# A change to a kernel

A Trainium2 kernel in Tile. Each change is traced through the code before it is run; then its result is given, and at the end why.

## The inputs

From the reference program:

~~~python
kernel_name = 'mk_decoder_postln_d1_seqx_r8_1e11f3'
~~~

The reference program's inputs, by name, type and shape:

~~~text
x: float32 [32, 64, 256]
ctx_512: float32 [32, 64, 64]
L0_attn_memory: float32 [256, 128]
L0_attn_Wq: float32 [1024, 256]
L0_attn_Wk: float32 [1024, 128]
L0_attn_Wv: float32 [1024, 128]
L0_attn_Wo: float32 [256, 1024]
L0_attn_log_beta: float32 [8]
L0_attn_g_state: float32 [256]
L0_attn_b_state: float32 [256]
L0_attn_g_mem: float32 [128]
L0_attn_b_mem: float32 [128]
L0_xattn_Wq: float32 [2048, 256]
L0_xattn_w_kc_q: float32 [16, 128, 192]
L0_xattn_w_kc_kv: float32 [16, 128, 64]
L0_xattn_W_qr: float32 [16, 192, 64]
L0_xattn_W_kr: float32 [16, 64, 64]
L0_xattn_Wo: float32 [256, 2048]
L0_ffn_weight: float32 [256, 256]
L0_ffn_scale_weight: float32 [256]
L0_ffn_bias: float32 [256]
~~~

## The kernel

This version passes the check below.

~~~python
from contextlib import ExitStack
import numpy as np
import concourse.bass as bass
import concourse.tile as tile
from concourse import mybir
from concourse.masks import make_identity
from concourse._compat import with_exitstack
F32 = mybir.dt.float32
AF = mybir.ActivationFunctionType
ALU = mybir.AluOpType
AX = mybir.AxisListType
PSUM = bass.MemoryType.PSUM
P = 128
NT = 2048
D = 256
NPAIR = NT // (2 * P)
H = 8
N = 256
MD = 128
STEPS = 3
NEWTON = 7
XG = 8
DC = 64
EPS = 1e-5
TOP = 8
NS = D + H
SLACK = 1e-3
STREAMS = 3
GUESS = (-0.472, 2.806)
@with_exitstack
def decoder_kernel(ctx: ExitStack, tc: tile.TileContext, t: dict, out: bass.AP):
    nc = tc.nc
    const = ctx.enter_context(tc.tile_pool(name="const", bufs=1))
    ps_s = ctx.enter_context(tc.tile_pool(name="ps_s", bufs=3, space=PSUM))
    ps_t = ctx.enter_context(tc.tile_pool(name="ps_t", bufs=2, space=PSUM))
    ps_m = ctx.enter_context(tc.tile_pool(name="ps_m", bufs=2, space=PSUM))
    ps_o = ctx.enter_context(tc.tile_pool(name="ps_o", bufs=1, space=PSUM))
    nc.scalar.add_instruction(
        mybir.InstLoadActFuncSet(
            name=nc.get_next_instruction_name(), engine=mybir.EngineType.Activation, ins=[], outs=[], act_func_set_id=6
        )
    )
    ident = const.tile([P, P], F32, name="ident")
    make_identity(nc, ident)
    eps = const.tile([P, 1], F32, name="eps")
    nc.gpsimd.memset(eps, EPS)
    one = const.tile([P, 1], F32, name="one")
    nc.gpsimd.memset(one, 1.0)
    first = const.tile([P, 2 * H, TOP], F32, name="first")
    nc.gpsimd.memset(first, 1.0)
    nc.gpsimd.memset(first[:, :, 0:1], 0.0)
    inv_k = const.tile([P, 1, TOP], F32, name="inv_k")
    rsq_k = const.tile([P, 1, TOP], F32, name="rsq_k")
    for k in range(TOP):
        nc.gpsimd.memset(inv_k[:, :, k : k + 1], 1.0 / (k + 1))
        nc.gpsimd.memset(rsq_k[:, :, k : k + 1], float(1.0 / np.sqrt(k + 1)))
    WK = const.tile([P, 2, H, N], F32, name="WK")
    VK = const.tile([P, 2, H, N], F32, name="VK")
    VO = const.tile([P, 2, H, NS], F32, name="VO")
    B = const.tile([P, 2, XG * P], F32, name="B")
    C = const.tile([P, XG, D], F32, name="C")
    fw = const.tile([P, 2, D], F32, name="fw")
    fb = const.tile([P, D], F32, name="fb")
    gb = const.tile([P, 2, 2], F32, name="gb")
    kvr = const.tile([P, NT // P, DC], F32, name="kvr")
    sums = const.tile([P, NPAIR, STEPS, 2, H], F32, name="sums")
    small = ctx.enter_context(tc.tile_pool(name="small", bufs=4))
    def ln_apply(dst, x2, n):
        st = small.tile([P, 2, 6], F32, tag="ln_st", name="ln_st")
        mv = small.tile([P, 2, 2], F32, tag="ln_mv", name="ln_mv")
        rs = small.tile([P, 2], F32, tag="ln_rs", name="ln_rs")
        tt = small.tile([P, 2], F32, tag="ln_tt", name="ln_tt")
        for j in range(n):
            nc.vector.bn_stats(st[:, j, :], x2[:, j, :])
            nc.vector.bn_aggr(mv[:, j, :], st[:, j, :])
        var = mv[:, 0:n, 1]
        rs, tt = rs[:, 0:n], tt[:, 0:n]
        nc.scalar.activation(rs, var, AF.Ln, bias=eps)
        nc.scalar.activation(rs, rs, AF.Exp, scale=-0.5)
        nc.vector.scalar_tensor_tensor(tt, var, EPS, rs, ALU.add, ALU.mult)
        nc.vector.scalar_tensor_tensor(tt, tt, -0.5, rs, ALU.mult, ALU.mult)
        nc.vector.scalar_tensor_tensor(rs, tt, 1.5, rs, ALU.add, ALU.mult)
        for j in range(n):
            nc.vector.tensor_scalar(
                dst[:, j, :], x2[:, j, :], mv[:, j, 0:1], rs[:, j : j + 1], ALU.subtract, ALU.mult
            )
    with tc.tile_pool(name="aprep", bufs=1) as ap1, tc.tile_pool(name="aload", bufs=3) as ap3:
        mem = ap1.tile([P, 2, MD], F32, name="mem")
        nc.sync.dma_start(mem, t["memory"].rearrange("(c p) d -> p c d", p=P))
        gbm = ap1.tile([P, 2], F32, name="gbm")
        nc.sync.dma_start(gbm[:, 0:1], t["g_mem"].rearrange("(p o) -> p o", o=1))
        nc.sync.dma_start(gbm[:, 1:2], t["b_mem"].rearrange("(p o) -> p o", o=1))
        hb = ap1.tile([P, H], F32, name="hb")
        nc.sync.dma_start(hb, t["log_beta"].partition_broadcast(P))
        for c in range(2):
            nc.scalar.dma_start(gb[:, c, 0:1], t["g_state"][c * P : (c + 1) * P].rearrange("(p o) -> p o", o=1))
            nc.scalar.dma_start(gb[:, c, 1:2], t["b_state"][c * P : (c + 1) * P].rearrange("(p o) -> p o", o=1))
        nc.scalar.activation(hb, hb, AF.Exp)
        nc.vector.tensor_scalar_mul(hb, hb, 0.5)
        mz = ap1.tile([P, 2, MD], F32, name="mz")
        ln_apply(mz, mem, 2)
        mnT = ap1.tile([P, N], F32, name="mnT")
        pt = ps_t.tile([P, 4, P], F32, tag="pt", name="pt_mem")
        for c in range(2):
            nc.tensor.transpose(pt[:, c, :], mz[:, c, :], ident)
        nc.vector.tensor_scalar(
            mnT, pt[:, 0:2, :].rearrange("p c n -> p (c n)"), gbm[:, 0:1], gbm[:, 1:2], ALU.mult, ALU.add
        )
        nc.gpsimd.memset(VO[:, :, :, D:NS], 0.0)
        for h in range(H):
            nc.gpsimd.memset(VO[:, :, h, D + h : D + h + 1], 1.0)
            wqv = ap3.tile([P, D + MD], F32, tag="wqv", name=f"wqv{h}")
            wk = ap3.tile([P, MD], F32, tag="wk", name=f"wk{h}")
            wo = ap3.tile([P, D], F32, tag="wo", name=f"wo{h}")
            rows = slice(h * P, (h + 1) * P)
            nc.sync.dma_start(wqv[:, 0:D], t["Wq"][rows, :])
            nc.sync.dma_start(wk, t["Wk"][rows, :])
            nc.sync.dma_start(wqv[:, D : D + MD], t["Wv"][rows, :])
            nc.sync.dma_start(wo, t["WoT"][rows, :])
            pg = ps_s.tile([P, 512], F32, tag="ps", name=f"pg{h}")
            nc.tensor.matmul(pg[:, 0 : D + MD], wk, wqv, start=True, stop=True)
            gp = ap3.tile([P, D + MD], F32, tag="gp", name=f"gp{h}")
            nc.scalar.copy(gp, pg[:, 0 : D + MD])
            pr = ps_m.tile([P, 512], F32, tag="pm", name=f"pr{h}")
            nc.tensor.matmul(pr[:, 0:N], gp[:, D : D + MD], mnT, start=True, stop=True)
            nc.tensor.matmul(pr[:, N : N + D], wqv[:, D : D + MD], wo, start=True, stop=True)
            ru = ap3.tile([P, N + D], F32, tag="ru", name=f"ru{h}")
            nc.scalar.activation(ru[:, 0:N], pr[:, 0:N], AF.Copy, scale=hb[:, h : h + 1])
            nc.scalar.copy(ru[:, N : N + D], pr[:, N : N + D])
            pk = ps_s.tile([P, 2, N], F32, tag="ps", name=f"pk{h}")
            for c in range(2):
                nc.tensor.matmul(pk[:, c, :], gp[:, c * P : (c + 1) * P], mnT, start=True, stop=True)
            nc.vector.tensor_scalar_mul(WK[:, :, h, :], pk, hb[:, h : h + 1])
            for c in range(2):
                last = small.tile([P, 1], F32, tag="last", name="last")
                pv = ps_m.tile([P, 512], F32, tag="pm", name=f"pv{h}_{c}")
                nc.tensor.matmul(pv, mnT[:, c * P : (c + 1) * P], ru, start=True, stop=True)
                nc.scalar.activation(last, pv[:, N - 1 : N], AF.Identity, scale=-1.0, bias=one)
                nc.vector.tensor_scalar(VK[:, c, h, :], pv[:, 0:N], last, None, ALU.add)
                nc.scalar.copy(VO[:, c, h, 0:D], pv[:, N : N + D])
        cs = ap1.tile([P, 2, DC], F32, tag="cs", name="cs")
        kv = ap1.tile([P, NT // P, DC], F32, tag="kv", name="kv")
        nc.gpsimd.dma_start(cs, t["rope"])
        nc.gpsimd.dma_start(kv, t["kv"].rearrange("(i p) d -> p i d", p=P))
        nc.gpsimd.dma_start(fw, t["fwT"].rearrange("(c p) o -> p c o", p=P))
        fs = ap1.tile([P, D], F32, name="fs")
        nc.gpsimd.dma_start(fs, t["fscale"].partition_broadcast(P))
        nc.gpsimd.dma_start(fb, t["fbias"].partition_broadcast(P))
        for c in range(2):
            nc.gpsimd.tensor_mul(fw[:, c, :], fw[:, c, :], fs)
        half = DC // 2
        wide = [P, NT // P, half]
        rot = ap1.tile([P, NT // P, DC], F32, tag="rot", name="rot")
        for a, b in ((0, half), (half, 0)):
            nc.gpsimd.tensor_mul(
                rot[:, :, a : a + half],
                kv[:, :, b : b + half],
                cs[:, 1:2, a : a + half].to_broadcast(wide),
            )
        nc.gpsimd.tensor_mul(kvr, kv, cs[:, 0:1, :].to_broadcast([P, NT // P, DC]))
        nc.gpsimd.tensor_add(kvr, kvr, rot)
    xload = ctx.enter_context(tc.tile_pool(name="xload", bufs=1))
    xp = ctx.enter_context(tc.tile_pool(name="xp", bufs=STREAMS + 1))
    wk2 = ctx.enter_context(tc.tile_pool(name="wk2", bufs=2))
    c4 = ctx.enter_context(tc.tile_pool(name="c4", bufs=4))
    sp = ctx.enter_context(tc.tile_pool(name="sp", bufs=STREAMS * H + 3))
    wp = ctx.enter_context(tc.tile_pool(name="wp", bufs=4))
    rp = ctx.enter_context(tc.tile_pool(name="rp", bufs=4))
    tp = ctx.enter_context(tc.tile_pool(name="tp", bufs=STREAMS))
    def prepare():
        for g in range(XG):
            wq = xload.tile([P, 2, D], F32, tag="xwq", name=f"xwq{g}")
            wc = xload.tile([96, 2, 2, P], F32, tag="xwc", name=f"xwc{g}")
            wr = xload.tile([64, 2, 192], F32, tag="xwr", name=f"xwr{g}")
            wkr = xload.tile([64, 2, DC], F32, tag="xwkr", name=f"xwkr{g}")
            wkv = xload.tile([P, 2, DC], F32, tag="xwkv", name=f"xwkv{g}")
            wo = xload.tile([P, 2, D], F32, tag="xwo", name=f"xwo{g}")
            rows = slice(g * 2 * P, (g + 1) * 2 * P)
            nc.sync.dma_start(wr, t["W_qrT"][g])
            nc.sync.dma_start(wkr, t["W_krT"][g])
            nc.sync.dma_start(wc, t["w_kc_qT"][g])
            nc.sync.dma_start(wq, t["xWq"][rows, :].rearrange("(h k) i -> k h i", k=P))
            nc.sync.dma_start(wkv, t["w_kc_kv"][2 * g : 2 * g + 2].rearrange("h k d -> k h d"))
            nc.sync.dma_start(wo, t["xWoT"][rows, :].rearrange("(h k) o -> k h o", k=P))
            pe = ps_m.tile([P, 512], F32, tag="pm", name=f"pe{g}")
            for h in range(2):
                for c in range(2):
                    at = (2 * h + c) * DC
                    nc.tensor.matmul(
                        pe[0:96, at : at + DC], wr[:, h, c * 96 : (c + 1) * 96], wkr[:, h, :], start=True, stop=True
                    )
            e_sb = xload.tile([96, 4, DC], F32, tag="xe", name=f"xe{g}")
            nc.scalar.copy(e_sb, pe[0:96, 0 : 4 * DC].rearrange("p (a d) -> p a d", d=DC))
            pf = ps_m.tile([P, 512], F32, tag="pm", name=f"pf{g}")
            for h in range(2):
                for c in range(2):
                    nc.tensor.matmul(
                        pf[:, h * DC : (h + 1) * DC], wc[:, h, c, :], e_sb[:, 2 * h + c, :], start=(c == 0), stop=(c == 1)
                    )
            f_sb = xload.tile([P, 2, DC], F32, tag="xf", name=f"xf{g}")
            nc.scalar.copy(f_sb, pf[:, 0 : 2 * DC].rearrange("p (a d) -> p a d", d=DC))
            pb = ps_m.tile([P, 512], F32, tag="pm", name=f"pb{g}")
            for c in range(2):
                for h in range(2):
                    at = (2 * c + h) * DC
                    nc.tensor.matmul(
                        pb[:, at : at + DC], wq[:, h, c * P : (c + 1) * P], f_sb[:, h, :], start=True, stop=True
                    )
            nc.vector.tensor_copy(
                B[:, :, g * P : (g + 1) * P], pb[:, 0 : 2 * P].rearrange("p (c d) -> p c d", d=P)
            )
            pc = ps_m.tile([P, 512], F32, tag="pm", name=f"pc{g}")
            for h in range(2):
                nc.tensor.matmul(pc[h * DC : (h + 1) * DC, 0:D], wkv[:, h, :], wo[:, h, :], start=True, stop=True)
            nc.scalar.copy(C[:, g, :], pc[:, 0:D])
            yield 8
    ROWS = 2 * H
    def row(name):
        return small.tile([P, ROWS], F32, tag=name, name=name)
    def scores(top, at, operands):
        ps = ps_s.tile([P, 2, N], F32, tag="ps", name="ps")
        for k in range(2):
            left, right = operands(k)
            for c in range(2):
                nc.tensor.matmul(ps[:, k, :], left[:, c, :], right[:, c, :], start=(c == 0), stop=(c == 1))
        s = sp.tile([P, 2, N], F32, tag="s", name="s")
        nc.scalar.copy(s, ps)
        for k in range(2):
            nc.vector.max(top[:, at + k, :], s[:, k, :])
        return s
    def guess(top):
        x1 = top[:, :, 0:1]
        y = tp.tile([P, ROWS, TOP], F32, tag="t_y", name="t_y")
        nc.vector.tensor_tensor(y, top, x1.to_broadcast([P, ROWS, TOP]), ALU.subtract)
        y2 = tp.tile([P, ROWS, TOP], F32, tag="t_y2", name="t_y2")
        nc.vector.tensor_mul(y2, y, y)
        m = tp.tile([P, ROWS, TOP], F32, tag="t_m", name="t_m")
        flat = lambda a: a.rearrange("p r k -> p (r k)")
        nc.vector.tensor_tensor_scan(flat(m), flat(first), flat(y), 0.0, ALU.mult, ALU.add)
        q = tp.tile([P, ROWS, TOP], F32, tag="t_q", name="t_q")
        nc.vector.tensor_tensor_scan(flat(q), flat(first), flat(y2), 0.0, ALU.mult, ALU.add)
        yield 0.8
        c1 = y2
        nc.vector.tensor_tensor(c1, m, inv_k.to_broadcast([P, ROWS, TOP]), ALU.mult)
        nc.vector.tensor_mul(m, m, c1)
        nc.vector.tensor_sub(m, m, q)
        nc.vector.tensor_scalar(m, m, 1.0, 1e-12, ALU.add, ALU.max)
        nc.scalar.activation(m, m, AF.Ln)
        nc.scalar.activation(m, m, AF.Exp, scale=0.5)
        yield 1.6
        nc.vector.tensor_tensor(m, m, rsq_k.to_broadcast([P, ROWS, TOP]), ALU.mult)
        nc.vector.tensor_sub(m, c1, m)
        nc.vector.tensor_tensor(m, m, y, ALU.min)
        tau = small.tile([P, ROWS, 1], F32, tag="tau8", name="tau8")
        nc.vector.tensor_reduce(tau, m, AX.X, ALU.max)
        d = row("d8")
        nc.vector.tensor_sub(d, y[:, :, TOP - 1], tau[:, :, 0])
        e = row("e8")
        nc.vector.tensor_scalar(e, d, GUESS[1], GUESS[0], ALU.mult, ALU.add)
        nc.vector.scalar_tensor_tensor(e, e, 0.0, d, ALU.max, ALU.mult)
        a = row("a0")
        nc.vector.scalar_tensor_tensor(a, tau[:, :, 0], -1.0, e, ALU.mult, ALU.subtract)
        yield 1.6
        return a
    def evaluate(s, bias, st):
        for j in range(2):
            for hp in range(H // 2):
                r = rp.tile([P, N, 2], F32, tag="r", name="r")
                for k in range(2):
                    at = j * H + 2 * hp + k
                    nc.scalar.activation(r[:, :, k], s[j][hp][:, k, :], AF.Relu, bias=bias[:, at : at + 1])
                nc.vector.bn_stats(st[:, j * (H // 2) + hp, :], r.rearrange("p n k -> p (n k)"))
                yield 0.8
    def norm(st):
        mean, m2 = st[:, :, 1:5:3], st[:, :, 2:6:3]
        f = small.tile([P, ROWS // 2, 2], F32, tag="f", name="f")
        nc.vector.scalar_tensor_tensor(f, mean, float(N), mean, ALU.mult, ALU.mult)
        nc.vector.tensor_add(f, f, m2)
        return mean, f
    def pairs(a):
        return a.rearrange("p (a k) -> p a k", k=2)
    def slope(mean, f, a):
        g = row("g")
        nc.vector.tensor_mul(pairs(g), mean, pairs(a))
        nc.vector.reciprocal(g, g)
        nc.vector.tensor_mul(pairs(g), f, pairs(g))
        lf = row("lf")
        nc.scalar.activation(pairs(lf), f, AF.Ln)
        e = row("e")
        nc.vector.scalar_tensor_tensor(e, lf, -1.0 / (2 * N), g, ALU.mult, ALU.mult)
        return g, e
    def threshold(s, top):
        x1 = top[:, :, 0]
        a = yield from guess(top)
        b = row("b")
        nc.vector.tensor_sub(b, a, x1)
        st = small.tile([P, ROWS // 2, 6], F32, tag="st", name="st")
        yield from evaluate(s, b, st)
        mean, f = norm(st)
        g0, e0 = slope(mean, f, a)
        yield 0.7
        ex = row("ex")
        nc.scalar.activation(ex, e0, AF.Exp)
        a1 = row("a1")
        nc.vector.tensor_mul(a1, a, ex)
        b = row("b")
        nc.vector.tensor_sub(b, a1, x1)
        w = row("w")
        nc.vector.scalar_tensor_tensor(w, e0, 1e-20, g0, ALU.add, ALU.mult)
        nc.vector.reciprocal(w, w)
        yield 0.7
        st = small.tile([P, ROWS // 2, 6], F32, tag="st", name="st")
        yield from evaluate(s, b, st)
        mean, f = norm(st)
        g1, e1 = slope(mean, f, a1)
        yield 0.7
        c = row("c")
        nc.vector.tensor_sub(c, g0, g1)
        nc.vector.tensor_mul(c, c, w)
        nc.vector.scalar_tensor_tensor(c, c, 0.5, e1, ALU.mult, ALU.mult)
        nc.vector.tensor_scalar(c, c, 0.5, -0.5, ALU.min, ALU.max)
        nc.vector.scalar_tensor_tensor(c, c, 1.0, e1, ALU.subtract, ALU.mult)
        h = row("h")
        nc.vector.scalar_tensor_tensor(h, c, 0.5, c, ALU.mult, ALU.mult)
        nc.vector.tensor_sub(h, h, c)
        nc.vector.scalar_tensor_tensor(h, h, 1.0, a1, ALU.add, ALU.mult)
        b = row("b")
        nc.vector.tensor_sub(b, h, x1)
        yield 1.4
        return b
    def threshold_long(s, top):
        x1 = top[:, :, 0]
        b = row("b")
        nc.vector.tensor_scalar(b, x1, -1.0, 1.0, ALU.mult, ALU.add)
        for it in range(NEWTON):
            st = small.tile([P, ROWS // 2, 6], F32, tag="st", name="st")
            yield from evaluate(s, b, st)
            mean, f = norm(st)
            d = row("d")
            rm = row("rm")
            nc.vector.reciprocal(pairs(rm), mean)
            if it == NEWTON - 1:
                nc.vector.tensor_scalar(pairs(d), f, 1.0, 0.5, ALU.subtract, ALU.mult)
            else:
                nc.scalar.activation(pairs(d), f, AF.Ln)
                nc.scalar.activation(d, d, AF.Exp, scale=0.5)
                nc.vector.tensor_sub(pairs(d), f, pairs(d))
            nc.vector.scalar_tensor_tensor(d, d, -1.0 / N, rm, ALU.mult, ALU.mult)
            new = row("b")
            nc.vector.tensor_add(new, b, d)
            b = new
            yield 1.0
        return b
    def weights(s, b, at):
        wT = wp.tile([P, 2, 2, P], F32, tag="wT", name="wT")
        for k in range(2):
            nc.vector.tensor_scalar(s[:, k, :], s[:, k, :], b[:, at + k : at + k + 1], 0.0, ALU.add, ALU.max)
        pt = ps_t.tile([P, 4, P], F32, tag="pt", name="pt_w")
        for k in range(2):
            for c in range(2):
                nc.tensor.transpose(pt[:, 2 * k + c, :], s[:, k, c * P : (c + 1) * P], ident)
        nc.scalar.activation(wT.rearrange("p h c n -> p (h c) n"), pt, AF.Square)
        return wT
    def transpose_pair(x2, name):
        pt = ps_t.tile([P, 4, P], F32, tag="pt", name=name)
        for c in range(2):
            for j in range(2):
                nc.tensor.transpose(pt[:, 2 * c + j, :], x2[:, j, c * P : (c + 1) * P], ident)
        return pt.rearrange("p (c j) n -> p c (j n)", c=2)
    def cross_tile(i, j, xT, y):
        kvd = wk2.tile([P, 2, DC], F32, tag="kvd", name="kvd")
        nc.gpsimd.tensor_copy(kvd, kvr[:, i : i + 1, :].to_broadcast([P, 2, DC]))
        bd = wk2.tile([P, 2, P], F32, tag="bd", name="bd")
        nc.gpsimd.memset(bd, 0.0)
        pt = ps_t.tile([P, 4, P], F32, tag="pt", name="pt_kv")
        nc.tensor.transpose(pt[:, 0, :], kvd.rearrange("p a d -> p (a d)"), ident)
        for a in range(2):
            rows = slice(a * DC, (a + 1) * DC)
            nc.vector.tensor_copy(bd[rows, :, rows], pt[rows, 0, :].rearrange("p (b l) -> p b l", b=2))
        pt = ps_t.tile([P, 4, P], F32, tag="pt", name="pt_bd")
        for b in range(2):
            nc.tensor.transpose(pt[:, b, :], bd[:, b, :], ident)
        kvbd = wk2.tile([P, 2, P], F32, tag="kvbd", name="kvbd")
        nc.scalar.copy(kvbd, pt[:, 0:2, :])
        yT = c4.tile([P, XG, P], F32, tag="c4", name="yT")
        for g in range(2):
            ps = ps_m.tile([P, 4, P], F32, tag="pm", name="py")
            for k in range(4):
                at = (4 * g + k) * P
                for c in range(2):
                    nc.tensor.matmul(
                        ps[:, k, :], B[:, c, at : at + P], xT[:, c, j * P : (j + 1) * P], start=(c == 0), stop=(c == 1)
                    )
            nc.scalar.copy(yT[:, 4 * g : 4 * g + 4, :], ps)
        e = c4.tile([P, 2 * XG, DC], F32, tag="c4", name="e")
        for g in range(2):
            ps = ps_m.tile([P, 4, P], F32, tag="pm", name="px")
            for k in range(4):
                for b in range(2):
                    rows = slice(b * DC, (b + 1) * DC)
                    nc.tensor.matmul(
                        ps[rows, k, :],
                        yT[:, 4 * g + k, rows],
                        bd[:, b, :],
                        start=True,
                        stop=True,
                    )
            psv = ps.rearrange("p k (h l) -> p (k h) l", h=2)
            mx = small.tile([P, 8, 1], F32, tag="xmx", name="xmx")
            nc.vector.tensor_reduce(mx, psv, AX.X, ALU.max)
            nc.vector.tensor_tensor(e[:, 8 * g : 8 * g + 8, :], psv, mx.to_broadcast([P, 8, DC]), ALU.subtract)
        nc.scalar.activation(e, e, AF.Exp)
        sm = small.tile([P, 2 * XG, 1], F32, tag="xsm", name="xsm")
        nc.vector.tensor_reduce(sm, e, AX.X, ALU.add)
        nc.vector.reciprocal(sm, sm)
        nc.gpsimd.tensor_mul(e, e, sm.to_broadcast([P, 2 * XG, DC]))
        yield 6
        ef = e.rearrange("p h l -> p (h l)")
        eT = c4.tile([P, XG, P], F32, tag="c4", name="eT")
        for g in range(2):
            pt = ps_t.tile([P, 4, P], F32, tag="pt", name="pt_e")
            for k in range(4):
                at = (4 * g + k) * P
                nc.tensor.transpose(pt[:, k, :], ef[:, at : at + P], ident)
            nc.scalar.copy(eT[:, 4 * g : 4 * g + 4, :], pt)
        cT = c4.tile([P, XG, P], F32, tag="c4", name="cT")
        for b in range(2):
            cols = slice(b * DC, (b + 1) * DC)
            pc = ps_m.tile([P, XG, DC], F32, tag="pm", name="pctx")
            nc.tensor.matmul(pc, kvbd[:, b, :], eT[:, :, cols], start=True, stop=True)
            nc.vector.tensor_copy(cT[:, :, cols], pc)
        po = ps_m.tile([P, D], F32, tag="pm", name="po_x")
        for g in range(XG):
            nc.tensor.matmul(po, cT[:, g, :], C[:, g, :], start=(g == 0), stop=(g == XG - 1))
        nc.vector.tensor_add(y[:, j, :], po, y[:, j, :])
        yield 6
    xv = t["x"].rearrange("(q j p) d -> q p j d", j=2, p=P)
    ov = out.rearrange("(q j p) d -> q p j d", j=2, p=P)
    HP = H // 2
    ITEMS = [(j, hp) for j in range(2) for hp in range(HP)]
    def pair(q, find):
        y = xp.tile([P, 2, D], F32, tag="x", name=f"x{q}")
        nc.sync.dma_start(y, xv[q])
        z = wk2.tile([P, 2, D], F32, tag="z", name=f"z{q}")
        ln_apply(z, y, 2)
        pt = transpose_pair(z, f"pt_z{q}")
        zT = wk2.tile([P, 2, 2 * P], F32, tag="xT", name=f"zT{q}")
        for c in range(2):
            nc.vector.tensor_scalar(zT[:, c, :], pt[:, c, :], gb[:, c, 0:1], gb[:, c, 1:2], ALU.mult, ALU.add)
        yield 4
        s = [[None] * HP, [None] * HP]
        top = tp.tile([P, ROWS, TOP], F32, tag="top", name="top")
        for j, hp in ITEMS:
            s[j][hp] = scores(
                top, j * H + 2 * hp, lambda k: (zT[:, :, j * P : (j + 1) * P], WK[:, :, 2 * hp + k, :])
            )
            yield 1.8
        for step in range(STEPS):
            b = yield from find(s, top)
            top = tp.tile([P, ROWS, TOP], F32, tag="top", name="top")
            ready = []
            po = None
            for n in range(len(ITEMS) + 1):
                if n < len(ITEMS):
                    j, hp = ITEMS[n]
                    ready.append(weights(s[j][hp], b, j * H + 2 * hp))
                if n == 0:
                    continue
                j, hp = ITEMS[n - 1]
                wT = ready.pop(0)
                if step < STEPS - 1:
                    s[j][hp] = scores(top, j * H + 2 * hp, lambda k: (wT[:, k], VK[:, :, 2 * hp + k, :]))
                    nc.gpsimd.tensor_copy(sums[:, q, step, j, 2 * hp : 2 * hp + 2], s[j][hp][:, :, N - 1])
                else:
                    if hp == 0:
                        po = ps_o.tile([P, NS], F32, tag="po", name="po_a")
                    for k in range(2):
                        for c in range(2):
                            nc.tensor.matmul(
                                po,
                                wT[:, k, c, :],
                                VO[:, c, 2 * hp + k, :],
                                start=(hp == 0 and k == 0 and c == 0),
                                stop=(hp == HP - 1 and k == 1 and c == 1),
                            )
                    if hp == HP - 1:
                        nc.vector.tensor_add(y[:, j, :], po[:, 0:D], y[:, j, :])
                        nc.vector.tensor_copy(sums[:, q, step, j, :], po[:, D:NS])
                yield 2.2
        ln_apply(y, y, 2)
        yield 2
        pt = transpose_pair(y, f"pt_x1{q}")
        xT = wk2.tile([P, 2, 2 * P], F32, tag="xT", name=f"x1T{q}")
        nc.scalar.copy(xT, pt)
        yield 2
        for j in range(2):
            yield from cross_tile(2 * q + j, j, xT, y)
        ln_apply(y, y, 2)
        yield 2
        pt = transpose_pair(y, f"pt_x2{q}")
        xT = wk2.tile([P, 2, 2 * P], F32, tag="xT", name=f"x2T{q}")
        nc.scalar.copy(xT, pt)
        for j in range(2):
            nc.gpsimd.tensor_add(y[:, j, :], y[:, j, :], fb)
            po = ps_m.tile([P, D], F32, tag="pm", name="po_f")
            for c in range(2):
                nc.tensor.matmul(po, xT[:, c, j * P : (j + 1) * P], fw[:, c, :], start=(c == 0), stop=(c == 1))
            nc.vector.tensor_add(y[:, j, :], po, y[:, j, :])
        o = wk2.tile([P, 2, D], F32, tag="z", name=f"o{q}")
        ln_apply(o, y, 2)
        nc.sync.dma_start(ov[q], o)
        yield 4
    def run(find, others):
        queue = list(range(NPAIR))
        running = [[18.0 * i, i, pair(queue.pop(0), find)] for i in range(STREAMS)]
        running += [[0.0, STREAMS + i, g] for i, g in enumerate(others)]
        while running:
            turn = min(running)
            try:
                turn[0] += next(turn[2])
            except StopIteration:
                if queue and turn[1] < STREAMS:
                    turn[2] = pair(queue.pop(0), find)
                else:
                    running.remove(turn)
    run(threshold, [prepare()])
    flat = sums.rearrange("p q s j h -> p (q s j h)")
    far = tp.tile([P, NPAIR * STEPS * ROWS], F32, tag="far", name="far", bufs=1)
    good = small.tile([P, 1], F32, tag="good", name="good")
    nc.vector.tensor_scalar(far, flat, 1.0 - SLACK, None, ALU.is_ge)
    nc.vector.scalar_tensor_tensor(far, flat, 1.0 + SLACK, far, ALU.is_le, ALU.mult)
    nc.vector.tensor_reduce(good, far, AX.X, ALU.add)
    pn = ps_m.tile([1, 1], F32, tag="pm", name="pn")
    nc.tensor.matmul(pn, good, one, start=True, stop=True)
    off = small.tile([1, 1], mybir.dt.int32, tag="off", name="off")
    nc.vector.tensor_scalar(off, pn, P * NPAIR * STEPS * ROWS - 0.5, None, ALU.is_le)
    again = nc.values_load(off[0:1, 0:1], min_val=0, max_val=1, skip_runtime_bounds_check_because="a comparison's result")
    with tc.If(again > 0):
        run(threshold_long, [])
def _arrays(a):
    f = np.ascontiguousarray
    xg = XG
    inv = (1.0 / np.float32(10000.0) ** (np.arange(0, DC, 2, dtype=np.float32) / np.float32(DC))).astype(np.float32)
    ang = np.arange(64, dtype=np.float32)[:, None] * inv[None, :]
    cos = np.repeat(np.cos(ang), 2, axis=-1)
    sin = np.repeat(np.sin(ang), 2, axis=-1)
    sin = np.concatenate([-sin[:, : DC // 2], sin[:, DC // 2 :]], axis=-1)
    rope = np.tile(np.stack([cos, sin], axis=1), (2, 1, 1)).astype(np.float32)
    return {
        "x": f(a["x"]).reshape(NT, D),
        "kv": f(a["ctx_512"]).reshape(NT, DC),
        "memory": f(a["L0_attn_memory"]),
        "Wq": f(a["L0_attn_Wq"]),
        "Wk": f(a["L0_attn_Wk"]),
        "Wv": f(a["L0_attn_Wv"]),
        "WoT": f(a["L0_attn_Wo"].T),
        "log_beta": f(a["L0_attn_log_beta"]),
        "g_state": f(a["L0_attn_g_state"]),
        "b_state": f(a["L0_attn_b_state"]),
        "g_mem": f(a["L0_attn_g_mem"]),
        "b_mem": f(a["L0_attn_b_mem"]),
        "xWq": f(a["L0_xattn_Wq"]),
        "w_kc_qT": f(a["L0_xattn_w_kc_q"].reshape(xg, 2, P, 2, 96).transpose(0, 4, 1, 3, 2)),
        "w_kc_kv": f(a["L0_xattn_w_kc_kv"]),
        "W_qrT": f(a["L0_xattn_W_qr"].reshape(xg, 2, 192, DC).transpose(0, 3, 1, 2)),
        "W_krT": f(a["L0_xattn_W_kr"].reshape(xg, 2, DC, DC).transpose(0, 3, 1, 2)),
        "xWoT": f(a["L0_xattn_Wo"].T),
        "fwT": f(a["L0_ffn_weight"].T),
        "fscale": f(a["L0_ffn_scale_weight"]),
        "fbias": f(a["L0_ffn_bias"]),
        "rope": f(rope),
    }
def kernel(**inputs):
    import concourse.bacc as _bacc
    from concourse.bass_utils import run_bass_kernel_spmd as _run
    nc = _bacc.Bacc("TRN2", target_bir_lowering=False, num_devices=1)
    arrays, args = {}, {}
    for name, a in _arrays({k: np.asarray(v) for k, v in inputs.items()}).items():
        arrays[f"in_{name}_dram"] = a
        args[name] = nc.dram_tensor(f"in_{name}_dram", a.shape, mybir.dt.from_np(a.dtype), kind="ExternalInput").ap()
    out = nc.dram_tensor("out_0_dram", (NT, D), F32, kind="ExternalOutput").ap()
    with tile.TileContext(nc) as tc:
        decoder_kernel(tc, args, out)
    r = _run(nc, [arrays], core_ids=[0])
    return np.asarray(r.results[0]["out_0_dram"]).reshape(32, 64, D)
~~~

## The check

Each version is built for the chip and then run in the instruction-level simulator with its race detector on. The run must end, and the outputs must be finite and agree with the reference within bounds. A version can fail by a data race, a semaphore race, a deadlock, NaN or inf, wrong values, a read of memory that it has not written, or a refusal by the build. The simulator fills memory that was never written with NaN and refuses most reads of bytes that still belong to an earlier tile. Tile gives a tile its slot at its first write; tiles of one tag take their slots in the order in which the code first writes them, while other ready work may be reordered; a deadlock over slots is found when the kernel is built. The race detector takes semaphore waits and drains, with what follows from them, as order. Queue order serves between TensorE's matmuls and transposes, except in the row-tile case below; on another engine it does not order a compute instruction's write after an earlier compute instruction's read, whatever the distance. It also counts as data races, when nothing orders them, two engines on one PSUM bank and 32-partition quadrant, reads included; two matmuls from different row tiles of one tiling mode into one bank and quadrant; and two Pool instructions in which different Q7 cores both read or both write the same 16 partitions, the cores being counted from each operand's start partition. A wait on an engine's compute instruction covers its earlier compute instructions. Most reads of SBUF or PSUM bytes last written under another tensor's name are refused, padding included.

## Change 1, to the kernel above

~~~diff
--- before.py
+++ after.py
@@ -18,7 +18,7 @@
 N = 256
 MD = 128
 STEPS = 3
-NEWTON = 7
+NEWTON = 10
 XG = 8
 DC = 64
 EPS = 1e-5
@@ -26,6 +26,8 @@
 NS = D + H
 SLACK = 1e-3
 STREAMS = 3
+OFFSET = 14.0
+SPREAD = 5.0
 GUESS = (-0.472, 2.806)
 @with_exitstack
 def decoder_kernel(ctx: ExitStack, tc: tile.TileContext, t: dict, out: bass.AP):
@@ -160,9 +162,9 @@
         nc.gpsimd.tensor_mul(kvr, kv, cs[:, 0:1, :].to_broadcast([P, NT // P, DC]))
         nc.gpsimd.tensor_add(kvr, kvr, rot)
     xload = ctx.enter_context(tc.tile_pool(name="xload", bufs=1))
-    xp = ctx.enter_context(tc.tile_pool(name="xp", bufs=STREAMS + 1))
+    xp = ctx.enter_context(tc.tile_pool(name="xp", bufs=STREAMS + 3))
     wk2 = ctx.enter_context(tc.tile_pool(name="wk2", bufs=2))
-    c4 = ctx.enter_context(tc.tile_pool(name="c4", bufs=4))
+    c4 = ctx.enter_context(tc.tile_pool(name="c4", bufs=3))
     sp = ctx.enter_context(tc.tile_pool(name="sp", bufs=STREAMS * H + 3))
     wp = ctx.enter_context(tc.tile_pool(name="wp", bufs=4))
     rp = ctx.enter_context(tc.tile_pool(name="rp", bufs=4))
@@ -438,7 +440,7 @@
     ov = out.rearrange("(q j p) d -> q p j d", j=2, p=P)
     HP = H // 2
     ITEMS = [(j, hp) for j in range(2) for hp in range(HP)]
-    def pair(q, find):
+    def pair(q, find, after):
         y = xp.tile([P, 2, D], F32, tag="x", name=f"x{q}")
         nc.sync.dma_start(y, xv[q])
         z = wk2.tile([P, 2, D], F32, tag="z", name=f"z{q}")
@@ -487,6 +489,8 @@
                         nc.vector.tensor_add(y[:, j, :], po[:, 0:D], y[:, j, :])
                         nc.vector.tensor_copy(sums[:, q, step, j, :], po[:, D:NS])
                 yield 2.2
+        after.append(rest(q, y))
+    def rest(q, y):
         ln_apply(y, y, 2)
         yield 2
         pt = transpose_pair(y, f"pt_x1{q}")
@@ -512,17 +516,22 @@
         yield 4
     def run(find, others):
         queue = list(range(NPAIR))
-        running = [[18.0 * i, i, pair(queue.pop(0), find)] for i in range(STREAMS)]
-        running += [[0.0, STREAMS + i, g] for i, g in enumerate(others)]
+        done = []
+        running = [[OFFSET * i, i, pair(queue.pop(0), find, done), 1.0] for i in range(STREAMS)]
+        running += [[0.0, STREAMS + i, g, 1.0] for i, g in enumerate(others)]
+        made = 100
         while running:
             turn = min(running)
             try:
-                turn[0] += next(turn[2])
+                turn[0] += next(turn[2]) * turn[3]
             except StopIteration:
                 if queue and turn[1] < STREAMS:
-                    turn[2] = pair(queue.pop(0), find)
+                    turn[2] = pair(queue.pop(0), find, done)
                 else:
                     running.remove(turn)
+            while done:
+                running.append([turn[0], made, done.pop(), SPREAD])
+                made += 1
     run(threshold, [prepare()])
     flat = sums.rearrange("p q s j h -> p (q s j h)")
     far = tp.tile([P, NPAIR * STEPS * ROWS], F32, tag="far", name="far", bufs=1)
~~~

### Trace

1. The hunks, in order.
- `NEWTON = 10`: trip count in `threshold_long`, used only inside `tc.If`.
- `OFFSET = 14.0`, `SPREAD = 5.0`: Python numbers that shape trace order.
- `xp` bufs go from 4 to 6, tag "x", 2*256*4 = 2048 bytes each. `c4` bufs go from 4 to 3, tag "c4", 4096 bytes each.
- `pair(q, find, after)` ends after the last step with `after.append(rest(q, y))`. `rest` holds the post-attention part, using tags "xT", "z", "c4", "pt", "pm", "kvd", "bd", "kvbd" and the small tags.
- `run` keeps lists with a multiplier. A finished pair's stream takes a new pair at once, and the `rest` generator is added with multiplier 5.

2. Space. `xp` adds 2*2048 = 4096 bytes and `c4` removes 4096. The net is zero, so the footprint is unchanged.

3. Names and Python state. `rest` uses `ov`, `fw`, `fb`, `transpose_pair` and `cross_tile`, all in the enclosing function. Its `y` is passed as an argument, so the writer and the name of those bytes do not change. `min(running)` compares time, then a unique index (0..2, 3, and 100 upwards), so generators are never compared. A `rest` has index 100 or more, so the guard `turn[1] < STREAMS` removes it when it ends. This closes.

4. Trace times of a pair. Initial work is 4 + 8*1.8 = 18.4. `threshold` yields 0.8+1.6+1.6 = 4.0, then 6.4, 0.7, 0.7, 6.4, 0.7, 1.4, which makes 20.3. The weights loop yields 8*2.2 = 17.6. Three steps give 113.7, so a pair lasts 132.1. Pairs 0, 1, 2 start at 0, 14, 28 and end at 132.1, 146.1, 160.1. Pairs 3, 4, 5 start at those same times. Pair 6 starts at 264.2.

5. Trace times of a rest starting at t, each yield multiplied by 5.
- t: `ln_apply(y, y, 2)`.
- t+10: transpose and `x1T`.
- t+20: cross tile j=0, first part. t+50: its second part.
- t+80: cross tile j=1, first part. t+110: its second part.
- t+140: `ln_apply`.
- t+150: `x2T`, the final matmuls and `o`.

Rests 0, 1, 2 have t = 132.1, 146.1, 160.1.

6. Does `c4` with three slots suffice? The first parts come at 152.1, 166.1 and 180.1, and the second part of rest 0 only at 182.1. At that point `e` of all three rests is live, filling three slots, and `eT` of rest 0 wants one. The last readers of `e` are the transposes of `g=1` into `pt_e`. `ps_t` has two slots, so both groups of transposes can finish before the first copy into `eT`, which frees `e`. `cT` likewise can follow both `pctx` matmuls, because `ps_m` has two slots. `e` of rest 2 can take the slot of its own `yT` once both `px` groups are done. This tight place does not by itself form a cycle.

7. Does tag "xT" (`wk2`, bufs=2) suffice? Its tiles in trace order around here are:
- `zT3` at 132.1, read by the scores of pair 3 until about 149.
- `x1T0` at 142.1, read by `cross_tile` for j=0 at 152.1 and for j=1 at 212.1.
- `zT4` at 146.1, read until about 163.
- `x1T1` at 156.1, read at 166.1 and 226.1.
- `zT5` at 160.1.
- `x1T2` at 170.1, read at 180.1 and 240.1.

The reading line is `B[:, c, at : at + P], xT[:, c, j * P : (j + 1) * P]`, so a tile stays live until the `py` matmuls of j=1. `zT4` can take `zT3`'s slot and `x1T1` can take `zT4`'s. The two slots then hold `x1T0` and `x1T1`, and `zT5` can have a slot only after the j=1 `py` matmuls of rest 0 or rest 1.

8. Can those matmuls run ahead of `zT5`? They write `ps = ps_m.tile([P, 4, P], F32, tag="pm", name="py")`. Tiles of tag "pm" are first written in code order, and rest 2's j=0 `py` (180.1) comes before rest 0's j=1 `py` (212.1). Rest 2's `py` reads `x1T2`, whose first write follows that of `zT5` in tag "xT". This gives a ring:
- `zT5` and `x1T2` wait for the release of `x1T0` or `x1T1`.
- That release waits for the j=1 `py` of rest 0 or rest 1.
- Each such `py` waits, by tag order, for rest 2's j=0 `py`.
- Rest 2's j=0 `py` waits for `x1T2`.

No other tile can leave tag "xT" to break it. Reordering of ready work does not help, since every link is a slot, a tag's order or a data dependency.

9. Was this present before the change? There the multiplier was 1, so `x1T` lasted from its copy, over a 2, then 6+6, to the j=1 `py`: 14 units. Starts were 18 apart and the next pair of a stream began only after its old tail. Three long-lived `x1T` tiles did not overlap. The stretch to 70 units against a 14-unit stagger creates the overlap.

10. Tag "x", six slots. `x0`..`x5` are written by 160.1 and `x6` at 264.2. `x0` is last read by `ln_apply(o, y, 2)` at 282.1, and the other five later still. `z6` and `o0` share tag "z", with `z6` first at 264.2. `z6` needs `x6` loaded, `x6` needs `x0` released, and `x0` needs `o0` written, which must follow `z6`. The tags `ln_st` and `ln_mv` order the tail of rest 0 behind pair 6 in the same way. This is a second, independent ring, met later.

11. Remaining places. `po_a` and `top` are written and read inside `pair` as before, and `sums` is written there. `NEWTON = 10` only repeats an existing body, ending at `it == NEWTON - 1`. The `If` block runs the same `run` with different yields inside the threshold, so the same tags are stretched there too. No new engine or operand combination appears, so no illegal instruction is indicated.

12. Weighing. Space, names and operands close. The "xT"/"pm" ring at rests 0 to 2 is forced by trace order and met first, and the "x"/"z" ring at pair 6 is forced too. Both are slot cycles, which are found when the kernel is built. The forecast is a deadlock.

Verdict before the run: it deadlocks (chance of passing: 4 in 100).

### Result

The version deadlocked.

~~~text
DeadlockException: Deadlock detected!
Tile x6_6657 (needed by I-6658, InstDMACopy from kernel.py::445) is waiting for a slot of tag 'x' of pool 'xp' (bufs=6); all of that tag's slots are held by x0_468, x1_621, x2_849, x3_3276, x4_3566, x5_3882.
Tile zT5_3905 (needed by I-3906, InstTensorScalarPtr from kernel.py::451) is waiting for a slot of tag 'xT' of pool 'wk2' (bufs=2); all of that tag's slots are held by x1T0_3503, x1T1_3836.
Tile kvd_5652 (needed by I-5653, InstTensorCopy from kernel.py::374) is waiting for a slot of tag 'kvd' (without tag= or offset=, a tile's tag is its name) of pool 'wk2' (bufs=2); all of that tag's slots are held by kvd_4386, kvd_5288.
Tile bd_5654 (needed by I-5655, InstMemset from kernel.py::376) is waiting for a slot of tag 'bd' (without tag= or offset=, a tile's tag is its name) of pool 'wk2' (bufs=2); all of that tag's slots are held by bd_4388, bd_5290.
Tile pt_w_4174 (needed by I-4175, InstMatmult from kernel.py::363) is waiting for a slot of tag 'pt' of pool 'ps_t' (bufs=2); all of that tag's slots are held by pt_x12_4163, pt_z5_3900.
If the tiles on a line above must be live at the same time, raise bufs= for their tag or give some of them another tag.
  line 591, in kernel: with tile.TileContext(nc) as tc:
~~~

## Trying a fix

Steps 8 and 10 found it: `zT5_3905` waits on `x1T0_3503` and `x1T1_3836`, and `x6_6657` on `x0_468` to `x5_3882`. Rests need separate transposed tiles; `SPREAD` must finish rest 0 before pair 6. Idle `xload` slots add no space.

~~~diff
--- before.py
+++ after.py
@@ -28,5 +28,5 @@
 STREAMS = 3
 OFFSET = 14.0
-SPREAD = 5.0
+SPREAD = 4.0
 GUESS = (-0.472, 2.806)
 @with_exitstack
@@ -495,5 +495,5 @@
         yield 2
         pt = transpose_pair(y, f"pt_x1{q}")
-        xT = wk2.tile([P, 2, 2 * P], F32, tag="xT", name=f"x1T{q}")
+        xT = xload.tile([P, 2, 2 * P], F32, tag=("xwq", "xwo", "xwc")[q % 3], name=f"x1T{q}")
         nc.scalar.copy(xT, pt)
         yield 2
@@ -503,5 +503,5 @@
         yield 2
         pt = transpose_pair(y, f"pt_x2{q}")
-        xT = wk2.tile([P, 2, 2 * P], F32, tag="xT", name=f"x2T{q}")
+        xT = xload.tile([P, 2, 2 * P], F32, tag=("xwq", "xwo", "xwc")[q % 3], name=f"x2T{q}")
         nc.scalar.copy(xT, pt)
         for j in range(2):
~~~

Rest 0 now ends its tracing at 252.1, before `x6` at 264.2. At most two `e` and two `kvbd` tiles live across yields, so three and two slots suffice. `prepare` is finished at 64; its three 2048-byte tags serve one rest each. Space is unchanged. The one remaining overlap, `po_a` of pair 1 before pair 0's last matmuls, forms no ring. The risk is reuse of the 96-partition tag `xwc`. Chance of passing: 86 in 100.

The patched version passed the check.

The run confirms that the three hunks together build and pass; neither `SPREAD = 4.0` nor the `xload` tags was tried alone, and nothing was run on a chip. The patch cures the fault and gives up a fifth of the stretch. "serve one rest each" is false: through `q % 3`, rests 0, 3 and 6 share `xwq`, one after another. "The one remaining overlap" is also too few: neighbouring streams repeat it, as `po_a` of pair 2 is first written at 142.5 and pair 1's last matmuls come at 143.9.

## Why change 1 failed

The deciding rule, stated by the check, is that tiles of one tag are first written in code order. A slot's last reader therefore must not follow, in another tag's order, a tile that waits, directly or through its data, for that slot while no other slot of the same tag can come free. Before the change each tail stayed inside its own pair, with multiplier 1 and an 18.0 stagger, so a transposed tile lived 14 units and its stream took no new pair meanwhile.

On a chip. The build stops while the instructions are being ordered, so no program exists and nothing reaches a chip.

The trace in hindsight. The forecast of a deadlock was right, and step 8 decided it. Step 10's ring fits the `x6` line, but whether it would deadlock alone was not run. The failing result does not settle step 6: tag "c4" is not among the waiting tags, and the transposes into `pt_e` at 182.1 come after the blocked `pt_w` in tag "pt", so `eT` of rest 0 could not yet ask for a slot. The patched version passes with three "c4" slots, but at multiplier 4 its tails meet differently, so it does not settle that step either. By the code, step 6 leaves out `kvbd`, which has two slots: were the "xT" ring absent, `pt_bd` of rest 2 (180.1) would hold one `ps_t` slot until the `pctx` matmuls of rest 0 free a `kvbd`. Only one slot would be left for the two `pt_e` groups, so its claim that both groups can finish before the first copy into `eT` is false, and that place closes a ring too. Step 11's remark on the `If` block was not run separately.

To carry over. When a change splits or stretches generators whose trace order is set by Python times, list each shared tag's first writes in time order and check that the last reader of every long-lived tile does not itself follow, in some other tag's order, a tile that waits, directly or through its data, for its slot while no other slot of that tag can come free.
